# Final group's residual sum moved from GpSimd to the Vector engine, split by batch, with an earlier first replicate on the Tensor engine

A Trainium2 kernel in raw Bass, reviewed for correctness before it was run.

## The reference

~~~python
import numpy as np
import jax
import jax.numpy as jnp
def _softmax(x, axis=-1):
    return jax.nn.softmax(x, axis=axis)
def _gelu(x):
    return jax.nn.gelu(x, approximate=True)
def _silu(x):
    return jax.nn.silu(x)
def _sigmoid(x):
    return jax.nn.sigmoid(x)
def _layernorm(x, axis=-1, eps=1e-05):
    m = jnp.mean(x, axis=axis, keepdims=True)
    v = jnp.var(x, axis=axis, keepdims=True)
    return (x - m) / jnp.sqrt(v + eps)
def _scatter_add(tgt, idx, src, axis=0):
    return tgt.at[idx].add(src)
def _segment_sum(src, seg, n):
    return jax.ops.segment_sum(src, seg, n)
kernel_name = 'mk_adj_ffn_d1_adj_r2_c25afa'
def setup_inputs(seed: int=0):
    np.random.seed(seed)
    _w = jnp.asarray
    def _rec_inputs():
        import jax
        import jax.numpy as jnp
        _gk = jax.random.key(seed)
        x = 7.22e-05 + 1 * jax.random.normal(jax.random.fold_in(_gk, 1), (16, 512, 128), jnp.float32)
        _a = jax.random.bernoulli(jax.random.fold_in(_gk, 2), 0.00390625, (512, 512))
        _a = jnp.logical_or(_a, jnp.swapaxes(_a, -1, -2))
        _a = jnp.logical_or(_a, jnp.eye(512, dtype=bool))
        _af = _a.astype(jnp.float32)
        _af = _af * jax.random.uniform(jax.random.fold_in(_gk, 3), (512, 512), jnp.float32, 0.05, 0.000976562)
        adj = _af
        return (x, adj)
    x, adj = _rec_inputs()
    def _L0_gnn_setup():
        import jax, jax.numpy as jnp
        import numpy as np
        N_STEPS = 8
        SPATIAL_SCALE = 1.0
        key = jax.random.key(seed)
        ks = jax.random.split(key, 6)
        B, N, D = (32, 512, 128)
        x = jax.random.normal(ks[0], (B, N, D), dtype=jnp.float32)
        adj_mx = jax.random.uniform(ks[1], (N, N), dtype=jnp.float32) / N
        alpha_train = jnp.ones((N,), dtype=jnp.float32)
        w = jnp.eye(D, dtype=jnp.float32) + 0.01 * jax.random.normal(ks[2], (D, D), dtype=jnp.float32)
        d = jax.random.uniform(ks[3], (D,), dtype=jnp.float32)
        fc_in_w = jax.random.normal(ks[4], (D, D), dtype=jnp.float32) * (1.0 / np.sqrt(D))
        fc_in_b = jnp.zeros((D,), dtype=jnp.float32)
        return {'x': x, 'adj_mx': adj_mx, 'alpha_train': alpha_train, 'w': w, 'd': d, 'fc_in_w': fc_in_w, 'fc_in_b': fc_in_b, 'vt': 0}
    _L0_gnn_all = _L0_gnn_setup()
    _L0_gnn_in = {k: v for k, v in _L0_gnn_all.items() if k in ('alpha_train', 'w', 'd', 'fc_in_w', 'fc_in_b')}
    del _L0_gnn_all
    def _L0_ffn_setup():
        import jax, jax.numpy as jnp
        import numpy as np
        NUM_EXPERTS = 8
        TOP_K = 2
        B, S, D = (8, 4096, 128)
        def _moe(tokens, router_w, w1, b1, w2, b2):
            N = tokens.shape[0]
            E = router_w.shape[0]
            logits = tokens.astype(jnp.float32) @ router_w.astype(jnp.float32).T
            probs = jax.nn.softmax(logits, axis=-1)
            rw, re = jax.lax.top_k(probs, TOP_K)
            if TOP_K > 1:
                rw = rw / jnp.maximum(rw.sum(-1, keepdims=True), 1e-12)
            rw = rw.astype(tokens.dtype)
            combine = jnp.zeros((N, E), tokens.dtype).at[jnp.arange(N)[:, None], re].set(rw)
            out = tokens
            for e in range(E):
                h = jax.nn.gelu(tokens @ w1[e] + b1[e], approximate=False)
                y = h @ w2[e] + b2[e]
                out = out + combine[:, e:e + 1] * y
            return out
        key = jax.random.key(seed)
        ks = jax.random.split(key, 4)
        scale = 1.0 / np.sqrt(D).astype(np.float32)
        return {'input_embeddings': jax.random.normal(ks[0], (B, S, D), jnp.float32), 'router_w': jax.random.normal(ks[1], (NUM_EXPERTS, D), jnp.float32) * scale, 'w1': jax.random.normal(ks[2], (NUM_EXPERTS, D, D), jnp.float32) * scale, 'b1': jnp.zeros((NUM_EXPERTS, D), jnp.float32), 'w2': jax.random.normal(ks[3], (NUM_EXPERTS, D, D), jnp.float32) * scale, 'b2': jnp.zeros((NUM_EXPERTS, D), jnp.float32)}
    _L0_ffn_all = _L0_ffn_setup()
    _L0_ffn_in = {k: v for k, v in _L0_ffn_all.items() if k in ('router_w', 'w1', 'b1', 'w2', 'b2')}
    del _L0_ffn_all
    return {'x': x, 'adj': adj, 'L0_gnn_alpha_train': _L0_gnn_in['alpha_train'], 'L0_gnn_w': _L0_gnn_in['w'], 'L0_gnn_d': _L0_gnn_in['d'], 'L0_gnn_fc_in_w': _L0_gnn_in['fc_in_w'], 'L0_gnn_fc_in_b': _L0_gnn_in['fc_in_b'], 'L0_ffn_router_w': _L0_ffn_in['router_w'], 'L0_ffn_w1': _L0_ffn_in['w1'], 'L0_ffn_b1': _L0_ffn_in['b1'], 'L0_ffn_w2': _L0_ffn_in['w2'], 'L0_ffn_b2': _L0_ffn_in['b2']}
def reference(x, adj, L0_gnn_alpha_train, L0_gnn_w, L0_gnn_d, L0_gnn_fc_in_w, L0_gnn_fc_in_b, L0_ffn_router_w, L0_ffn_w1, L0_ffn_b1, L0_ffn_w2, L0_ffn_b2):
    import jax
    import jax.numpy as jnp
    def _L0_gnn_ref(x, adj_mx, alpha_train, w, d, fc_in_w, fc_in_b, vt):
        import jax, jax.numpy as jnp
        import numpy as np
        N_STEPS = 8
        SPATIAL_SCALE = 1.0
        x0 = jax.lax.stop_gradient(x)
        h = jnp.einsum('bnd,ed->bne', x, fc_in_w) + fc_in_b
        alph = jax.nn.sigmoid(alpha_train)[:, None]
        d_clamped = jnp.clip(d, 0.0, 1.0)
        w_eff = w * d_clamped @ w.T
        dt = jnp.float32(SPATIAL_SCALE / N_STEPS)
        def euler_step(h, _):
            ax = jnp.einsum('nm,bmd->bnd', adj_mx, h)
            f = alph * 0.5 * (ax - h) + h @ w_eff - h + x0
            return (h + dt * f, None)
        h, _ = jax.lax.scan(euler_step, h, None, length=N_STEPS)
        return h
    def _L0_ffn_ref(input_embeddings, router_w, w1, b1, w2, b2):
        import jax, jax.numpy as jnp
        import numpy as np
        NUM_EXPERTS = 8
        TOP_K = 2
        B, S, D = (8, 4096, 128)
        def _moe(tokens, router_w, w1, b1, w2, b2):
            N = tokens.shape[0]
            E = router_w.shape[0]
            logits = tokens.astype(jnp.float32) @ router_w.astype(jnp.float32).T
            probs = jax.nn.softmax(logits, axis=-1)
            rw, re = jax.lax.top_k(probs, TOP_K)
            if TOP_K > 1:
                rw = rw / jnp.maximum(rw.sum(-1, keepdims=True), 1e-12)
            rw = rw.astype(tokens.dtype)
            combine = jnp.zeros((N, E), tokens.dtype).at[jnp.arange(N)[:, None], re].set(rw)
            out = tokens
            for e in range(E):
                h = jax.nn.gelu(tokens @ w1[e] + b1[e], approximate=False)
                y = h @ w2[e] + b2[e]
                out = out + combine[:, e:e + 1] * y
            return out
        b, s, d = input_embeddings.shape
        tokens = input_embeddings.reshape(b * s, d)
        return _moe(tokens, router_w, w1, b1, w2, b2).reshape(b, s, d)
    x = x + _L0_gnn_ref(_layernorm(x, axis=-1), adj, L0_gnn_alpha_train, L0_gnn_w, L0_gnn_d, L0_gnn_fc_in_w, L0_gnn_fc_in_b, 0)
    x = x + _L0_ffn_ref(_layernorm(x, axis=-1), L0_ffn_router_w, L0_ffn_w1, L0_ffn_b1, L0_ffn_w2, L0_ffn_b2)
    return x
_drawn_inputs = setup_inputs
def setup_inputs(seed=0):
    import zlib
    import numpy as np
    out = dict(_drawn_inputs(seed))
    spreads = {'L0_gnn_alpha_train': (1.0, 0.6),
     'L0_gnn_fc_in_b': (0.0, 0.1),
     'L0_ffn_b1': (0.0, 0.446),
     'L0_ffn_b2': (0.0, 0.307)}
    factors = {'adj': 3.03}
    for name, (base, spread) in spreads.items():
        noise = np.random.default_rng([zlib.crc32(name.encode()), seed]).standard_normal(out[name].shape)
        drawn = base * np.exp(spread * noise) if base else spread * noise
        out[name] = jnp.asarray(drawn.astype(out[name].dtype))
    for name, factor in factors.items():
        out[name] = (out[name] * factor).astype(out[name].dtype)
    return out
~~~

## The kernel before

This version passed the check below.

Parts that the change does not touch are left out, as marked.

~~~python
import concourse.bass as bass
from concourse import mybir
from contextlib import ExitStack
from math import comb as binomial
FP32 = mybir.dt.float32
F32R = mybir.dt.float32r
I32 = mybir.dt.int32
ALU = mybir.AluOpType
ACT = mybir.ActivationFunctionType
AX = mybir.AxisListType
P = 128
STEPS = 8
DT = 1.0 / STEPS
EPS = 1e-5
BABY = 3
LAG = 5
RING = 6
def build(nc, x, adj, alpha, w, d, fc_w, fc_b, router_w, w1, b1, w2, b2, comb_rows, x0_rows, z_rows, res_rows, out):
    B, N, D = x.shape
    E = router_w.shape[0]
    NT = N // P
    GB = 2
    GROUPS = B // GB
    T = NT * GB
    ITEMS = GB * E
    W = GB * D
    C = 2 * E
    R = 32
    H = N // 2
    K = STEPS + 1
    assert D == P and K == BABY * BABY and N == 512
    ctx = ExitStack()
    with ctx:
        def sb(name, shape, dt=FP32):
            return ctx.enter_context(nc.sbuf_tensor(name, shape, dt))
        def sem(name):
            return ctx.enter_context(nc.semaphore(name))
# ... lines 38 to 43 left out
        LT = sb("LT", [P, BABY, 2, NT, N], F32R)
        M = sb("M", [P, 2, BABY, BABY, D], F32R)
# ... lines 46 to 61 left out
        GT = sb("GT", [P, GB, BABY, 2, N], F32R)
        y1s = GT[:, 1].rearrange("p i s n -> p (i s n)")[:, 0:2 * T * D] \
            .rearrange("p (s t b c) -> p s t b c", s=2, t=NT, b=GB)
        Q = sb("Q", [P, BABY, NT, GB, D])
# ... lines 66 to 69 left out
        SK = scr[:, 0]
# ... lines 71 to 112 left out
        bank = [ctx.enter_context(nc.psum_tensor(f"bank{i}", [P, 512], FP32)) for i in range(8)]
# ... lines 114 to 163 left out
        RT_OWN = 17
        MASKED = -3.0e38
        GT_BANK = [3, 2, 0, 1]
        Y1_BANK = [3, 2, 0, 1]
        H8_BANK = [4, 5, 6, 7]
        REP_ITEMS = [0, 2, 6, 8, 14]
        REP_BANK, REP_PE = [3, 7], 6
        Z_SCALE, Z_AT = 5, [8, 10]
        BY_PE = GROUPS - 2
        ROUTE_AT = [0, 1, 3, 4]
        UP_BANK, SUM_BANK = [4, 5, 6], [0, 1]
        X0_BANK, X0_SETUP = [0, 5], [6, 7]
        CREP_BANK, FR_BANK, V2_BANK = [1, 3, 2], [3, 0, 7], 3
        ZT_FIRST = [7, 6]
        ZT_BANK, OT_BANK, LG_BANK = [7, 3], [2, 0], 7
# ... lines 179 to 195 left out
        def _(sp):
            sp.sem_inc(out_add, 1)
            sp.sem_inc(out_stored, 1)
            sp.dma_start(alpha_rows[:, :], alpha.rearrange("(t p) -> t p", p=P)).then_inc(alpha_in, 16)
# ... lines 200 to 206 left out
            def store(h):
                for b in range(GB):
                    sp.wait_ge(out_add, 1 + GB * h + b + 1)
                    sp.dma_start(of_group(out_v, h, b), outs[:, b, :, :]).then_inc(out_stored, 16)
            def store_blocks(h):
                for b in range(GB):
                    sp.wait_ge(out_add, 1 + GB * h + b + 1)
                    for j in range(4):
                        sp.dma_start(out_blocks[bass.ds(h, 1), b, j, :, :, :].rearrange("o q i a -> (o q) i a"),
                                     outs[32 * j:32 * (j + 1), b, :, :].rearrange("p t (i a) -> p (t i) a", a=32)) \
                            .then_inc(out_stored, 16)
            def keep_res(h):
                sp.wait_ge(res_ready, h + 1)
                for b in range(GB):
                    sp.dma_start(res_rows[b].rearrange("(t p) c -> p t c", p=P), res[:, :, b, :]).then_inc(res_kept, 16)
            def blocks_of_res(h):
                sp.wait_ge(res_kept, 32 * h + 32)
# ... lines 224 to 256 left out
            def blocks_of_z(g):
                for b in range(GB):
                    sp.wait_ge(z_ready, GB * g + b + 1)
                    sp.dma_start(z_rows[b].rearrange("(t p) c -> p t c", p=P), z[:, :, b, :]).then_inc(z_kept, 16)
                sp.wait_ge(z_kept, 32 * g)
# ... lines 262 to 267 left out
            def expert_weights(h, g=None, more=False):
# ... lines 269 to 276 left out
                if more:
                    keep_x0(g + 1)
                if g is not None:
                    sp.wait_ge(q_ready, T * g + T)
                else:
                    sp.wait_ge(sc_ready, ITEMS * h)
                sp.wait_ge(comb_stored, 64 * h + 64)
                if g is not None:
                    replicate(h, 0, 2, 0, 0)
                    if more:
# ... lines 287 to 289 left out
                replicate(h, 2, 2, 0, 6)
                if g is not None:
                    sp.wait_ge(h8_mm, NT * g + NT)
                replicate(h, 3, 6, 1, 0)
# ... lines 294 to 300 left out
            next_x(2)
            with sp.Fori(1, GROUPS - 2) as g:
                expert_weights(g - 1, g, True)
                next_x(g + 2)
                blocks_of_z(g)
                store_blocks(g - 1)
            for g in range(GROUPS - 2, GROUPS):
                expert_weights(g - 1, g, g < GROUPS - 1)
                if g < GROUPS - 1:
                    blocks_of_z(g)
                    store_blocks(g - 1)
            expert_weights(GROUPS - 1)
            for h in range(GROUPS - 2, GROUPS):
                store(h)
            sp.wait_ge(out_stored, 1 + 128 * BY_PE + 32 * (GROUPS - BY_PE))
        @block.gpsimd
        def _(pool):
# ... lines 318 to 326 left out
            def variance(n, g):
# ... lines 328 to 330 left out
                nc.gpsimd.tensor_tensor(mv[:, n, 0:3:2, :].rearrange("p k t -> p t k"), bn[:, n, :, 1:3],
                                        bn[:, n, :, 4:6], ALU.add).then_inc(ln_sums[n], 1)
                pool.wait_ge(ln_sums[n], 3 * g + 1)
                nc.gpsimd.tensor_tensor(mv[:, n, 0, :], mv[:, n, 0, :], nhalf[:, :], ALU.mult)
                nc.gpsimd.tensor_scalar(mv[:, n, 2, :], mv[:, n, 2, :], 1.0 / D, EPS, ALU.mult, ALU.add)
                nc.gpsimd.tensor_scalar(ve[:, n, :], mv[:, n, 1, :], 0.25, None, ALU.mult).then_inc(ln_sums[n], 1)
                pool.wait_ge(ln_sums[n], 3 * g + 2)
                nc.gpsimd.tensor_tensor(mv[:, n, 1, :], mv[:, n, 1, :], ve[:, n, :], ALU.mult).then_inc(ln_sums[n], 1)
                pool.wait_ge(ln_sums[n], 3 * g + 3)
                nc.gpsimd.tensor_tensor(ve[:, n, :], mv[:, n, 1, :], mv[:, n, 2, :], ALU.add).then_inc(ln_ve[n], 1)
            def inverse_root(n, g):
                variance(n, g)
                pool.wait_ge(ln_ve[n], g + 1)
                nc.gpsimd.tensor_tensor(rstd[:, n, :], ve[:, n, :], nhalf[:, :], ALU.pow).then_inc(ln_rstd[n], 1)
                pool.wait_ge(ln_rstd[n], 2 * g + 1)
                nc.gpsimd.tensor_tensor(shift[:, n, :], mv[:, n, 0, :], rstd[:, n, :], ALU.mult).then_inc(ln_rstd[n], 1)
            def turned_out(h, b):
                pool.wait_ge(resq_in, 64 * h + 64)
                pool.wait_ge(y_turned, GB * h + b + 1)
                turned = outs[:, b, :, :].rearrange("p t c -> p (t c)")
                nc.gpsimd.tensor_tensor(turned, turned, resq[:, b, :], ALU.add).then_inc(out_add, 1)
            def residual(h):
                pool.wait_ge(z_ready, GB * h + GB)
                if isinstance(h, int) and h > BY_PE:
                    pool.wait_ge(out_add, 1 + GB * h)
                elif isinstance(h, int):
                    pool.wait_ge(res_kept, 32 * h)
                else:
                    pool.wait_ge(out_add, 1 + GB * h)
                nc.gpsimd.tensor_tensor(res, x1, z, ALU.add).then_inc(res_ready, 1)
            inverse_root(0, 0)
            def iteration(g, first=False, final=False):
                if not first:
                    residual(g - 1)
                if not final:
                    inverse_root(0, g + 1)
                inverse_root(1, g)
                if not first and not final:
                    for b in range(GB):
                        turned_out(g - 1, b)
            iteration(0, first=True)
            with pool.Fori(1, GROUPS - 1) as g:
                iteration(g)
            iteration(GROUPS - 1, final=True)
            residual(GROUPS - 1)
        @block.scalar
        def _(act):
            def high(dst, src):
                return nc.scalar.activation(dst, src, ACT.Copy)
            act.wait_ge(cols_ready, 1)
            nc.scalar.activation(node[:, 0, :], cols[:, A_COL:A_COL + NT], ACT.Exp, scale=-1.0).then_inc(sig_exp, 1)
            def scale_x0(g):
                act.wait_ge(ln_rstd[0], 2 * g + 2)
                for t in range(T):
                    last = nc.scalar.activation(x0[:, t // GB, t % GB, :], xn[:, t // GB, t % GB, :], ACT.Identity,
                                                bias=shift[:, 0, t:t + 1], scale=rstd[:, 0, t:t + 1])
                last.then_inc(x0_ready, 1)
            def high_x0(g):
                act.wait_ge(x0_ready, g + 1)
                for b in range(GB):
                    high(x0s[:, 0, :, b], x0[:, :, b]).then_inc(x0_hi, 1)
            def copy_x(g):
                act.wait_ge(x0_ready, g + 1)
                if not (isinstance(g, int) and g == 0):
                    act.wait_ge(xq_ready, g)
                high(xg[:, :, :, :], xn[:, :, :, :]).then_inc(xg_copied, 1)
            def high_x0t(g, banks=X0_BANK):
                for b in range(GB):
                    act.wait_ge(x0t_mm, GB * g + b + 1)
                    high(GT[:, b, 0, 0, :], bank[banks[b]][:, :]).then_inc(x0t_hi, 1)
            def high_turned(g):
                for b in range(GB):
                    act.wait_ge(x0_turned, GB * (g - 2) + b + 1)
                    high(GT[:, b, 0, 0, :], x0t[:, b, :]).then_inc(x0t_hi, 1)
            def high_gt(g, k, turn):
                act.wait_ge(gt_mm, 2 * GB * g + turn + 1)
                high(GT[:, k // 2, 1 + k % 2, 0, :], bank[GT_BANK[k]][:, :]).then_inc(gt_hi, 1)
            def high_lt(k, tiles=range(NT)):
# ... lines 409 to 457 left out
            def scale_z(g, b, t):
                if t == 0:
                    act.wait_ge(ln_rstd[1], 2 * g + 2)
                k = GB * t + b
                last = nc.scalar.activation(z[:, t, b, :], x1[:, t, b, :], ACT.Identity,
                                            bias=shift[:, 1, k:k + 1], scale=rstd[:, 1, k:k + 1])
                if t == NT - 1:
                    last.then_inc(z_ready, 1)
            def item_high(h, i):
                act.wait_ge(sc_ready, ITEMS * h + i + 1)
# ... lines 468 to 470 left out
            def experts(h, g=None, more=False):
                for i in range(ITEMS):
# ... lines 473 to 476 left out
                    nc.scalar.activation(hid[:, i % 2, :], bank[UP_BANK[i % 3]][:, :], ACT.Gelu,
                                         bias=cols[:, B1_COL + e:B1_COL + e + 1]).then_inc(gelu_done, 1)
                    if i == 1 and g is None:
                        copy_comb(h)
                    if i >= 1:
                        item_high(h, i - 1)
                    if Z_SCALE < i <= Z_SCALE + NT and g is not None:
                        scale_z(g, 1, i - Z_SCALE - 1)
                    if i - 1 in Z_AT and g is not None and not more:
                        high_z(1, Z_AT.index(i - 1))
                    if i == ITEMS - 4 and not more:
                        copy_sum(h, 0)
                item_high(h, ITEMS - 1)
                if more:
                    high_turned(g + 1)
                if g is not None and not more:
                    route_tanh(g)
                if not more:
# ... lines 495 to 498 left out
            def iteration(g, first=False, final=False):
# ... lines 500 to 515 left out
                if first:
# ... lines 517 to 521 left out
                    high_gt(g + 1, 2, 2)
                else:
                    experts(g - 1, g, not final)
                    if not final:
                        for k in range(3):
                            high_gt(g + 1, k, k)
            iteration(0, first=True)
            with act.Fori(1, GROUPS - 1) as g:
                iteration(g)
            iteration(GROUPS - 1, final=True)
            experts(GROUPS - 1)
        @block.vector
        def _(dve):
# ... lines 535 to 545 left out
            def normalise(n, dst, src, t):
                return v.tensor_scalar(dst[:, t // GB, t % GB, :], src[:, t // GB, t % GB, :],
                                       mv[:, n, 0, t:t + 1], rstd[:, n, t:t + 1], ALU.add, ALU.mult)
            def scale_first_x0():
                dve.wait_ge(ln_rstd[0], 1)
# ... lines 551 to 553 left out
            def scale_z(g, b, half):
                if b == 0 and half == 0:
                    dve.wait_ge(ln_rstd[1], 2 * g + 2)
                for t in (2 * half, 2 * half + 1):
                    last = normalise(1, z, x1, GB * t + b)
                if half == 1:
                    last.then_inc(z_ready, 1)
            own = [0]
            def step(ins):
# ... lines 563 to 596 left out
            v.tensor_scalar(node[:, 3, :], node[:, 2, :], DT * 0.5, None, ALU.mult).then_inc(node_ready, 1)
            step(v.tensor_scalar(node[:, 0, :], node[:, 2, :], -DT * 0.5, 1.0 - DT, ALU.mult, ALU.add))
            dve.wait_ge(pool_const, 1)
            def diagonal(t):
                dve.wait_ge(adj_scaled, t + 1)
                diag = Lnat[:, t, t * P:(t + 1) * P]
                v.scalar_tensor_tensor(out=diag, in0=ident[:, :], scalar=node[:, 0, t:t + 1],
                                       in1=diag, op0=ALU.mult, op1=ALU.add).then_inc(lnat_ready, 1)
            def low_natural(t):
                dve.wait_ge(lnat_hi, t + 1)
# ... lines 607 to 625 left out
            v.tensor_scalar(ident_dt, ident[:, :], DT, None, ALU.mult)
            v.tensor_scalar(ones[:, :], ident[:, :], 0.0, 1.0, ALU.mult, ALU.add).then_inc(ones_ready, 1)
            scale_first_x0()
            power_out(1, 2, 1, bank[3])
            low_lt(1, [1])
            for t in range(2):
                v.tensor_reduce(node[:, 4, t:t + 1], Lnat[:, t, :], AX.X, ALU.add)
            power_out(2, 3, 2, bank[3])
            for b in range(GB):
                low_x0(0, b)
            low_lt(1, [2])
            for t in range(2, NT):
                last = v.tensor_reduce(node[:, 4, t:t + 1], Lnat[:, t, :], AX.X, ALU.add)
            last.then_inc(lnat_summed, 1)
            power_out(3, 5, 4, bank[1])
            def sum_powers(i):
                for k in range(STEPS - i):
                    last = v.scalar_tensor_tensor(out=SK[:, k, :], in0=Rp[:, i - 1, :], scalar=DT * binomial(k + i, i),
                                                  in1=ident_dt if i == 1 else SK[:, k, :],
                                                  op0=ALU.mult, op1=ALU.add)
                step(last)
            def evacuate_crep(c):
# ... lines 648 to 665 left out
            both = ident[:, 0:2 * R].rearrange("p (k r) -> p k r", r=R)
            v.tensor_tensor(pick[:, :, :], both[:, :, 0:E], both[:, :, E:2 * E], ALU.add)
            v.tensor_reduce(quarters[:, :, :], ident[:, :].rearrange("p (b h r) -> p b h r", b=GB, r=R), AX.X, ALU.add)
            first = P - R
            v.tensor_scalar(rts[:, 0:first], ident[:, 0:first], 0.0, None, ALU.mult)
# ... lines 671 to 673 left out
            for c in range(BABY):
                dve.wait_ge(fr_mm, c + 1)
                for r in range(BABY):
                    k = STEPS - (BABY * c + r)
                    src = bank[FR_BANK[c]][:, r * D:(r + 1) * D]
                    if k == STEPS:
                        last = v.tensor_copy(SK[:, k, :], src)
                    else:
                        last = v.scalar_tensor_tensor(out=SK[:, k, :], in0=src, scalar=float(binomial(STEPS, k)),
                                                      in1=ident_dt if k == STEPS - 1 else SK[:, k, :],
                                                      op0=ALU.mult, op1=ALU.add)
                last.then_inc(m_sum, 1)
                if c == 0:
                    low_lt(2, [0])
                else:
                    low_gt(0, 2 * c - 1, 1 + c)
            for b in range(GB):
# ... lines 691 to 694 left out
            def bias_term(i):
                cj = crep.rearrange("p (j i) c -> p j i c", i=BABY)
                for t in range(NT):
                    last = v.scalar_tensor_tensor(out=bias[:, t], in0=cj[:, :, i, :], scalar=node[:, 3 + i, t:t + 1],
                                                  in1=cj[:, :, 0, :] if i == 1 else bias[:, t],
                                                  op0=ALU.mult, op1=ALU.add)
                step(last)
            dve.wait_ge(crep_ready, BABY)
# ... lines 703 to 707 left out
            dve.wait_ge(v2_read, 1)
            step(v.tensor_reduce(node[:, 5, :], v2_diag, AX.X, ALU.add))
            low_lt(2, [2])
            bias_term(2)
# ... lines 712 to 715 left out
            def split_b2():
# ... lines 717 to 719 left out
                step(v.tensor_copy(b2_top.bitcast(F32R), b2_raw[:, 0]))
                step(v.tensor_tensor(b2_top, b2_top, b2_high, ALU.add))
                for b in range(GB):
                    for half in range(2):
# ... lines 724 to 732 left out
            def route_start(h):
                dve.wait_ge(lg_mm, h + 1)
                routed(h, 1, v.transpose(lgT[:, :, :].rearrange("p t r -> p (t r)"), bank[LG_BANK][:, 0:H]))
                lg = lgT[:, :, 0:C].rearrange("p t (s e) -> p t e s", s=2)
                routed(h, 2, v.tensor_reduce(rt[:, 2], lg, AX.X, ALU.add))
                routed(h, 3, v.tensor_reduce(rm[:, 0, :], rt[:, 2], AX.X, ALU.max))
                routed(h, 4, v.tensor_tensor(rt[:, 0], rt[:, 2], per_token(0), ALU.subtract))
            def route_on(h, part):
                if part == 0:
# ... lines 742 to 745 left out
                    routed(h, 8, v.scalar_tensor_tensor(out=rt[:, 1], in0=rt[:, 3], scalar=MASKED, in1=rt[:, 0],
                                                        op0=ALU.mult, op1=ALU.add))
                    v.tensor_reduce(rm[:, 3, :], rt[:, 1], AX.X, ALU.max).then_inc(rt_pre, 1)
                elif part == 1:
                    dve.wait_ge(rt_pre, h + 1)
                    routed(h, 9, v.tensor_tensor(rt[:, 2], rt[:, 1], per_token(3), ALU.subtract))
                    routed(h, 10, v.scalar_tensor_tensor(out=rt[:, 5], in0=rt[:, 2], scalar=0.0, in1=rank[:, :, :],
                                                        op0=ALU.is_equal, op1=ALU.mult))
                    routed(h, 11, v.tensor_reduce(rm[:, 2, :], rt[:, 5], AX.X, ALU.max))
                    v.tensor_tensor(rt[:, 4], rt[:, 5], per_token(2), ALU.is_equal).then_inc(rt_own, 1)
                elif part == 2:
                    dve.wait_ge(rt_tanh, h + 1)
                    v.tensor_scalar(rm[:, 5, :], rm[:, 4, :], -0.5, 0.5, ALU.mult, ALU.add)
                    routed(h, 13, v.tensor_scalar(rm[:, 6, :], rm[:, 4, :], 0.5, 0.5, ALU.mult, ALU.add))
                    v.tensor_tensor(rt[:, 0], rt[:, 3], per_token(5), ALU.mult)
                    routed(h, 14, v.tensor_tensor(rt[:, 5], rt[:, 4], per_token(6), ALU.mult))
                else:
                    routed(h, 15, v.tensor_tensor(cc[:, :, 3, :], rt[:, 0], rt[:, 5], ALU.add))
                    routed(h, 16, v.tensor_copy(cc[:, :, 0:4:2, :].bitcast(F32R), twice(cc[:, :, 3, :])))
                    routed(h, 17, v.tensor_tensor(cc[:, :, 1, :], cc[:, :, 3, :], cc[:, :, 0, :], ALU.subtract))
                    if not (isinstance(h, int) and h == 0):
                        dve.wait_ge(comb_stored, 64 * h)
                        dve.wait_ge(ct_high, h)
                    v.transpose(comb_out[:, :], cc[:, :, :, :].rearrange("p t k e -> p (t k e)")).then_inc(comb_ready, 1)
            def low_z(g, b, banks=ZT_BANK):
                dve.wait_ge(zt_hi, GB * g + b + 1)
                last = banks is ZT_BANK
                low(zt_part(1, b, last), bank[banks[b]][:, :], zt_part(0, b, last)).then_inc(zt_lo, 1)
            def turn_z(g, b):
                dve.wait_ge(zq_in[b], 64 * g)
                v.transpose(zt[:, b, :], zq[:, b, :]).then_inc(z_turned, 1)
            def low_turned_z(g, b):
                dve.wait_ge(zt_hi, GB * g + b + 1)
                low(zt_part(1, b), zt[:, b, :], zt_part(0, b)).then_inc(zt_lo, 1)
            def add_out(h, b):
                dve.wait_ge(ot_mm, GB * (h - BY_PE) + b + 1)
                dve.wait_ge(res_ready, h + 1)
                dve.wait_ge(out_stored, 1 + 128 * BY_PE + 32 * (h - BY_PE))
                v.tensor_tensor(outs[:, b, :, :], bank[OT_BANK[b]][:, :].rearrange("p (t c) -> p t c", c=D),
                                res[:, :, b, :], ALU.add).then_inc(out_add, 1)
            def turn_y(h, b):
                dve.wait_ge(down_mm, ITEMS * h + E * (b + 1))
                dve.wait_ge(out_stored, 1 + 128 * h)
                v.transpose(outs[:, b, :, :].rearrange("p t c -> p (t c)"), bank[SUM_BANK[b]][:, :]).then_inc(y_turned, 1)
            def scale_item(h, i, by_pe):
                dve.wait_ge(gelu_done, ITEMS * h + i + 1)
                if by_pe:
                    dve.wait_ge(rep_mm, i + 1)
                elif i in REP_ITEMS:
                    dve.wait_ge(rep_in[REP_ITEMS.index(i)], 16 * h + 16)
                if i >= 3:
                    wait_low(dve, h, i - 3)
                v.tensor_tensor(scaled[:, i % 3, :], hid[:, i % 2, :], bank[REP_BANK[i % 2]][:, :] if by_pe else rep(i),
                                ALU.mult).then_inc(sc_ready, 1)
            def item_low(h, i):
                dve.wait_ge(sc_hi, ITEMS * h + i + 1)
                low(scs[:, i % RING, 1, :], scaled[:, i % 3, :], scs[:, i % RING, 0, :]).then_inc(sc_lo, 1)
            def experts(h, g=None, more=False):
                for i in range(ITEMS):
                    scale_item(h, i, g is None and i < REP_PE)
                    if i == 0 and g is None:
                        add_out(h - 1, 1)
                    if i >= 1:
                        item_low(h, i - 1)
                    if i == ITEMS - 2 and g is not None and not more:
                        route_start(g)
                    if i == ITEMS - 1 and g is not None and not more:
                        route_on(g, 0)
                    if Z_SCALE <= i < Z_SCALE + 2 and g is not None:
                        scale_z(g, 0, i - Z_SCALE)
                    if i - 1 in Z_AT and g is not None and not more:
                        low_z(g, Z_AT.index(i - 1))
                item_low(h, ITEMS - 1)
                if more:
                    for b in range(GB):
                        turn_z(g, b)
                    for b in range(GB):
                        low_turned(g + 1, b)
                    turn_y(h, 0)
                    for b in range(GB):
                        low_turned_z(g, b)
                    low_gt(g + 1, 0, 0)
                elif g is not None:
                    for part in range(1, 4):
                        route_on(g, part)
                if more:
                    turn_y(h, 1)
                else:
                    add_out(h, 0)
                    if g is None:
                        add_out(h, 1)
                if more:
                    low_gt(g + 1, 1, 1)
                    low_gt(g + 1, 2, 2)
                    route_start(g)
            def iteration(g, first=False, final=False):
                if not first and not final:
                    norm_x_stats(g + 1, 0)
                if not first:
                    low_gt(g, 3, 3)
                if not first and not final:
                    norm_x_stats(g + 1, 1)
                def low_y2(p):
                    dve.wait_ge(y2_hi, 2 * g + p + 1)
                    low(y2s[:, 1, 2 * p:2 * p + 2], Q[:, 2, 2 * p:2 * p + 2],
                        y2s[:, 0, 2 * p:2 * p + 2]).then_inc(y2_lo, 1)
                if not first:
                    dve.wait_ge(res_ready, g)
                for i in range(T):
                    b, t = q_tile(i)
                    dve.wait_ge(q_mm, T * g + i + 1)
                    src = bank[GT_BANK[i % 4]][:, 0:BABY * D].rearrange("p (j c) -> p j c", c=D)
                    v.tensor_tensor(Q[:, :, t, b, :], src, bias[:, t], ALU.add).then_inc(q_ready, 1)
                    if not first and i in ROUTE_AT:
                        route_on(g - 1, ROUTE_AT.index(i))
                    if first and i in (1, 3):
                        low_weights(i // 2)
                    if i == T - 3:
                        low_y2(0)
                    if not final and i == T - 2:
                        low_x0(g + 1, 0)
                low_y2(1)
                if not final:
                    low_x0(g + 1, 1)
                def low_y1(t):
                    dve.wait_ge(y1_hi, NT * g + t + 1)
                    low(y1s[:, 1, t], y1[:, t], y1s[:, 0, t]).then_inc(y1_lo, 1)
                for t in range(NT):
# ... lines 874 to 876 left out
                    v.tensor_tensor(y1[:, t], bank[Y1_BANK[t]][:, 0:W].rearrange("p (b c) -> p b c", c=D),
                                    Q[:, 1, t], ALU.add).then_inc(y1_add, 1)
                    if t >= 1:
                        low_y1(t - 1)
                low_y1(NT - 1)
                dve.wait_ge(xg_copied, g + 1)
                dve.wait_ge(q_ready, T * g + T)
                v.tensor_tensor(Q[:, 0], Q[:, 0], xg[:, :, :, :], ALU.add).then_inc(xq_ready, 1)
                if not first and not final:
                    for b in range(GB):
                        turn_x0(g + 1, b)
                def x1_stats(t):
                    dve.wait_ge(x1_add, NT * g + t + 1)
                    for b in range(GB):
                        ln_stats(1, g, x1, GB * t + b)
                dve.wait_ge(xq_ready, g + 1)
                if not first:
                    dve.wait_ge(ln_rstd[1], 2 * g)
                for t in range(NT):
                    dve.wait_ge(h8_mm, NT * g + t + 1)
                    v.tensor_tensor(x1[:, t], bank[H8_BANK[t]][:, 0:W].rearrange("p (b c) -> p b c", c=D),
                                    Q[:, 0, t], ALU.add).then_inc(x1_add, 1)
                    if t >= 1:
                        x1_stats(t - 1)
                x1_stats(NT - 1)
                if first:
# ... lines 903 to 913 left out
                    route_start(g)
                else:
                    experts(g - 1, g, not final)
            iteration(0, first=True)
            with dve.Fori(1, GROUPS - 1) as g:
                iteration(g)
            iteration(GROUPS - 1, final=True)
            experts(GROUPS - 1)
        @block.tensor
        def _(pe):
# ... lines 924 to 1033 left out
                            last = pe.matmul(bank[LG_BANK][:, 0:H], rts[:, first:first + P],
                                             zt_part(s, b, final)[:, half * H:(half + 1) * H],
                                             start=(b + half + s == 0), stop=(b + half + s == 3))
                last.then_inc(lg_mm, 1)
            def transpose_z(g, b, banks=ZT_BANK):
                pe.wait_ge(z_ready, GB * g + b + 1)
                for t in range(NT):
                    last = pe.transpose(bank[banks[b]][:, t * P:(t + 1) * P], z[:, t, b, :], ident[:, :])
                last.then_inc(zt_mm, 1)
            def transpose_out(h, b):
                pe.wait_ge(yt_copied, GB * (h - BY_PE) + b + 1)
                for t in range(NT):
                    last = pe.transpose(bank[OT_BANK[b]][:, t * P:(t + 1) * P], yT[:, t * P:(t + 1) * P], ident[:, :])
                last.then_inc(ot_mm, 1)
            def replicate(h, i):
                if i >= 2:
                    pe.wait_ge(sc_ready, ITEMS * h + i - 1)
                for half in range(2):
                    last = pe.matmul(bank[REP_BANK[i % 2]][:, half * H:(half + 1) * H],
                                     pick[:, half, i:i + 1].to_broadcast([P, P]), combT[:, :], start=True, stop=True)
                last.then_inc(rep_mm, 1)
            def experts(h, g=None, more=False):
                for s in range(ITEMS + LAG):
                    if s < ITEMS:
                        b, e = s // E, s % E
                        if s >= 3:
                            pe.wait_ge(gelu_done, ITEMS * h + s - 2)
                        elif g is not None:
                            pe.wait_ge(x1_add, NT * g + s + 1)
                        mm3(bank[UP_BANK[s % 3]][:, :], w1s[:, 0, e, :], w1s[:, 1, e, :],
                            zt_part(0, b, g is None), zt_part(1, b, g is None), True, True).then_inc(up_mm, 1)
                        if s == 1 and g is None:
                            transpose_out(h - 1, 1)
                        if s == 3 and g is None:
                            pe.wait_ge(ct_high, h + 1)
                            replicate(h, 0)
                        if 3 <= s < REP_PE + 2 and g is None:
                            replicate(h, s - 2)
                    i = s - LAG
                    if i >= 0:
                        b, e = i // E, i % E
                        pe.wait_ge(sc_hi, ITEMS * h + i + 1)
                        if i == 0 and g is None:
                            pe.wait_ge(out_add, 1 + GB * h)
                        for k in range(2):
                            pe.matmul(bank[SUM_BANK[b]][:, :], w2s[:, k, e, :], scs[:, i % RING, 0, :],
                                      start=(e == 0 and k == 0), stop=False)
                        if e == 0:
                            for half in range(2):
                                pe.matmul(bank[SUM_BANK[b]][:, half * H:(half + 1) * H], b2s[:, b, half, :], combT[:, :],
                                          start=False, stop=False)
                        wait_low(pe, h, i)
                        pe.matmul(bank[SUM_BANK[b]][:, :], w2s[:, 0, e, :], scs[:, i % RING, 1, :],
                                  start=False, stop=(e == E - 1)).then_inc(down_mm, 1)
                    if s in Z_AT and g is not None and not more:
                        transpose_z(g, Z_AT.index(s))
                    if s == ITEMS - 1 and not more:
                        transpose_out(h, 0)
                    if s == ITEMS - 2 and g is not None and not more:
                        logits(g, True)
                    if s >= ITEMS and more:
                        if s == ITEMS:
                            pe.wait_ge(x0_lo, GB * (g + 1) + GB)
                        if s < ITEMS + NT:
                            nodes_product_tile(0, s - ITEMS)
                if more:
                    nodes_product(1)
# ... lines 1101 to 1103 left out
                    pe.wait_ge(y_turned, GB * h + GB)
                elif g is None:
                    transpose_out(h, 1)
            def iteration(g, first=False, final=False):
                if not first:
                    nodes_product(3)
                else:
                    pe.wait_ge(m_lo, 1)
                    pe.wait_ge(v2_read, 1)
                for i in range(T):
                    b, t = q_tile(i)
                    if i in (0, 2):
                        pe.wait_ge(gt_lo, 2 * GB * g + (2 * GB if first else 2 * b + 2))
                        pe.wait_ge(x0t_lo, GB * g + b + 1)
                    if i >= 4:
# ... lines 1119 to 1135 left out
                if first:
                    pe.wait_ge(x0_ready, g + 2)
                    transpose_x0(0)
                    pe.wait_ge(x1_add, NT * g + 2)
                    transpose_x0(1)
                    pe.wait_ge(x0_lo, GB * (g + 2))
# ... lines 1142 to 1148 left out
                    logits(g)
                else:
                    experts(g - 1, g, not final)
            iteration(0, first=True)
            with pe.Fori(1, GROUPS - 1) as g:
                iteration(g)
            iteration(GROUPS - 1, final=True)
            experts(GROUPS - 1)
_INS = ['x', 'adj', 'L0_gnn_alpha_train', 'L0_gnn_w', 'L0_gnn_d', 'L0_gnn_fc_in_w', 'L0_gnn_fc_in_b',
        'L0_ffn_router_w', 'L0_ffn_w1', 'L0_ffn_b1', 'L0_ffn_w2', 'L0_ffn_b2']
def kernel(**inputs):
# ... lines 1160 to 1165 left out
    for name in _INS:
        a = _np.ascontiguousarray(inputs[name])
        arrays[f"in_{name}_dram"] = a
        args.append(nc.dram_tensor(f"in_{name}_dram", a.shape, _mybir.dt.from_np(a.dtype), kind="ExternalInput").ap())
    shape = arrays["in_x_dram"].shape
    E, (B, N) = inputs["L0_ffn_router_w"].shape[0], shape[0:2]
    args.append(nc.dram_tensor("comb_rows", (B // 2, 2, E, N), _mybir.dt.float32, kind="Internal").ap())
    args.append(nc.dram_tensor("x0_rows", (2, N, shape[2]), _mybir.dt.float32, kind="Internal").ap())
    args.append(nc.dram_tensor("z_rows", (2, N, shape[2]), _mybir.dt.float32, kind="Internal").ap())
    args.append(nc.dram_tensor("res_rows", (2, N, shape[2]), _mybir.dt.float32, kind="Internal").ap())
    args.append(nc.dram_tensor("out_0_dram", shape, _mybir.dt.float32, kind="ExternalOutput").ap())
# ... lines 1177 to 1180 left out
~~~

## The change

The last group's residual `x1 + z` used to run on GpSimd as one full-tile add, gated on both outputs of the previous group. It now runs on VectorE in two halves. Half b=0 runs as soon as `add_out(6, 0)` has released its part of `res`, and half b=1 runs just before the last `add_out`. In the closing expert pass the Tensor engine also issues the first gate replication one slot earlier, so the first `scale_item` can start sooner.

~~~diff
--- before.py
+++ after.py
@@ -371,9 +371,8 @@
             iteration(0, first=True)
             with pool.Fori(1, GROUPS - 1) as g:
                 iteration(g)
             iteration(GROUPS - 1, final=True)
-            residual(GROUPS - 1)
         @block.scalar
         def _(act):
             def high(dst, src):
                 return nc.scalar.activation(dst, src, ACT.Copy)
@@ -778,12 +777,17 @@
                 dve.wait_ge(zt_hi, GB * g + b + 1)
                 low(zt_part(1, b), zt[:, b, :], zt_part(0, b)).then_inc(zt_lo, 1)
             def add_out(h, b):
                 dve.wait_ge(ot_mm, GB * (h - BY_PE) + b + 1)
-                dve.wait_ge(res_ready, h + 1)
+                dve.wait_ge(res_ready, h + 1 + (b if h == GROUPS - 1 else 0))
                 dve.wait_ge(out_stored, 1 + 128 * BY_PE + 32 * (h - BY_PE))
                 v.tensor_tensor(outs[:, b, :, :], bank[OT_BANK[b]][:, :].rearrange("p (t c) -> p t c", c=D),
                                 res[:, :, b, :], ALU.add).then_inc(out_add, 1)
+            def last_residual(h, b):
+                dve.wait_ge(z_ready, GB * h + b + 1)
+                dve.wait_ge(out_add, 1 + GB * (h - 1) + b + 1)
+                dve.wait_ge(x1_add, NT * h + NT)
+                v.tensor_tensor(res[:, :, b, :], x1[:, :, b, :], z[:, :, b, :], ALU.add).then_inc(res_ready, 1)
             def turn_y(h, b):
                 dve.wait_ge(down_mm, ITEMS * h + E * (b + 1))
                 dve.wait_ge(out_stored, 1 + 128 * h)
                 v.transpose(outs[:, b, :, :].rearrange("p t c -> p (t c)"), bank[SUM_BANK[b]][:, :]).then_inc(y_turned, 1)
@@ -832,9 +836,12 @@
                     turn_y(h, 1)
                 else:
                     add_out(h, 0)
                     if g is None:
+                        last_residual(h, 1)
                         add_out(h, 1)
+                    else:
+                        last_residual(g, 0)
                 if more:
                     low_gt(g + 1, 1, 1)
                     low_gt(g + 1, 2, 2)
                     route_start(g)
@@ -1063,9 +1070,9 @@
                         mm3(bank[UP_BANK[s % 3]][:, :], w1s[:, 0, e, :], w1s[:, 1, e, :],
                             zt_part(0, b, g is None), zt_part(1, b, g is None), True, True).then_inc(up_mm, 1)
                         if s == 1 and g is None:
                             transpose_out(h - 1, 1)
-                        if s == 3 and g is None:
+                        if s == 2 and g is None:
                             pe.wait_ge(ct_high, h + 1)
                             replicate(h, 0)
                         if 3 <= s < REP_PE + 2 and g is None:
                             replicate(h, s - 2)
~~~

## The check

The check is the build for the chip, then a run in the instruction-level simulator with its race detector on. The run must end, and the outputs must be finite and agree with the reference within bounds. The ways it can end:

A. it passes
B. a data race: two accesses to the same memory (SBUF, PSUM or DRAM) that nothing orders, a PSUM bank conflict among them
C. a semaphore race: a wait that different increments can meet, or an increment or clear that is not ordered with a wait and can change what the wait sees
D. deadlock or hang: instructions wait on each other for ever, whether the build finds the cycle, the simulator stops, or the run times out
E. NaN or inf turns up in an output or on the way
F. wrong values: finite, but they differ from the reference by more than the check allows
G. a read of memory that was never written or still holds another tile's data, or an access out of bounds
H. the build refuses the kernel: no space, an operand or instruction that the hardware rules do not allow, or a check of the builder such as low-precision accumulation
I. the chip stops the program with an error

## The review, before the run

Constants: GROUPS=8, GB=2, BY_PE=6, ITEMS=16, NT=4. `experts` runs with `more=False` only as `experts(6, 7)` and `experts(7)`. The group indices there are plain integers, so `h == GROUPS - 1` is decided at build time.

**`res_ready`.** This is the riskiest count, since two engines now increment it.
- Pool runs `residual(0)` to `residual(6)`, giving 7. VectorE's `last_residual(7, 0)` makes 8 and `last_residual(7, 1)` makes 9.
- VectorE cannot raise it to 8 before Pool's seventh increment, because `add_out(6, 0)` comes first and waits for 7.
- `add_out(6, 1)` waits for 7, `add_out(7, 0)` for 8 and `add_out(7, 1)` for 9. Each matches the half it reads.
- `iteration(7)` still waits for 7. The `keep_res` wait is for h+1 with h at most 5. The old total was 8, so no unseen wait can need more than that.

**`res` reuse.**
- `last_residual(7, 0)` overwrites `res[:, :, 0, :]`, last read by `add_out(6, 0)`. Its `out_add` wait is 1+12+0+1 = 14: one from SP, twelve from `turned_out` for h=0..5, one from `add_out(6, 0)`.
- `last_residual(7, 1)` waits for 15, which is `add_out(6, 1)`, issued at i=0 of `experts(7)`. Both producers come earlier in the same queue, so neither wait can hang.
- `add_out(6, 1)` reads only b=1, so the early b=0 write does not disturb it.
- The DMA reads of `res` finished before `residual(6)`, which waits `res_kept` 192. VectorE inherits that order through `res_ready` 7.
- The same-engine read after write is covered by the `res_ready` waits in `add_out`.

**`z` and `x1`.**
- The `x1_add` wait is 4·7+4 = 32, the full total.
- `z_ready` reaches 14 over groups 0..6. For group 7, VectorE adds one at i=6 and ScalarE adds one at i=9.
- Could ScalarE supply number 15 first? Before its last `scale_z` it has passed `item_high(6, 8)`, which needs `scale_item(6, 8)`. VectorE issues that after its own `z_ready` increment, so 15 is VectorE's and 16 is ScalarE's. `transpose_z` already relied on this order.
- `z` and `x1` are now read at the very end of `experts(7)`. No later iteration writes them. `yT`, `outs`, `scs` and `scaled` are already written in `experts(6)`, before the old GpSimd add read `z` and `x1`, so a harmful alias would have shown before.

**Earlier `replicate(7, 0)`.**
- It writes bank 3, last used by `transpose_z(7, 1)` and read by `high_z` and `low_z`. The closing logits consume that result on PE before `experts(7)`. The `ct_high` wait for 8 also follows `comb_ready` 8, which VectorE raises after `low_z`.
- Bank 7 is still written by `replicate(7, 1)` at s=3, after the same wait, so `route_start`'s read of `LG_BANK` is over.
- Deadlock test: `ct_high` 8 comes from `copy_comb(7)` at ScalarE i=1. That needs up-products 0 and 1, both issued before s=2, and `comb_ready` 8 from `experts(6, 7)`. `copy_comb` precedes `item_high(7, 0)`, the first step needing `scale_item(7, 0)` and hence `rep_mm`. There is no cycle.
- Items 1 to 5 are still replicated at s=3..7, so the `rep_mm` counts hold. `combT` is not rewritten afterwards.
- `scaled[:, 0]` is safe. PE passed `wait_low` for item 15 of `experts(6)` before signalling `rep_mm`.

**Stores.** `add_out(7, b)` needs `out_stored` 1+768+32 = 801, which is both stores of group 6. They depend on `out_add` 14 and 15, both raised before `add_out(7, 0)`. The final wait for 833 is unchanged.

**Operands and numerics.** VectorE computes in fp32, as the Trainium skill's "VectorE: DVE Perf Modes" says, and the same two terms are added. Nothing uninitialised is read.

Least trust: the two-engine order behind `z_ready` 15, and the hidden body of `copy_comb`, whose waits must not depend on PE's s=3.

Chances: A 90%, B 4%, C 2%, D 2%, E 0.3%, F 1%, G 0.3%, H 0.3%, I 0.1%.
Forecast: A

## The result

The version passed the check.

## An earlier try

An earlier version of this change failed with a data race:

~~~text
RaceCondition: Single-core race (core 0)
WRITE(scr) without proper synchronization with prior op READ(scr) which is DVE instruction #977, but this WRITE is only synchronized with DVE instructions through #975.
Prior Instruction I-2005 : DVE TensorTensor wait:S[out_stored]>=769 out=[dt.float32@outs_set:[[1024, 128], [1, 512]]] in=[dt.float32@bank2_set:[[512, 128], [1, 512]], dt.float32@scr_set+1152:[[2304, 128], [256, 4], [1, 128]]] op=AluOpType.add  update:S[out_add]++1
Current Instruction I-2008 : DVE TensorTensor wait:S[x1_add]>=32 out=[dt.float32@scr_set+1152:[[2304, 128], [256, 4], [1, 128]]] in=[dt.float32@Q_set:[[3072, 128], [256, 4], [1, 128]], dt.float32@scr_set:[[2304, 128], [256, 4], [1, 128]]] op=AluOpType.add  update:S[res_ready]++1
~~~

From that version to this one:

~~~diff
--- before.py
+++ after.py
@@ -778,18 +778,19 @@
                 low(zt_part(1, b), zt[:, b, :], zt_part(0, b)).then_inc(zt_lo, 1)
             def add_out(h, b):
                 dve.wait_ge(ot_mm, GB * (h - BY_PE) + b + 1)
                 dve.wait_ge(res_ready, h + 1 + (b if h == GROUPS - 1 else 0))
                 dve.wait_ge(out_stored, 1 + 128 * BY_PE + 32 * (h - BY_PE))
                 v.tensor_tensor(outs[:, b, :, :], bank[OT_BANK[b]][:, :].rearrange("p (t c) -> p t c", c=D),
                                 res[:, :, b, :], ALU.add).then_inc(out_add, 1)
             def last_residual(h, b):
                 dve.wait_ge(z_ready, GB * h + b + 1)
+                dve.wait_ge(out_add, 1 + GB * (h - 1) + b + 1)
                 dve.wait_ge(x1_add, NT * h + NT)
                 v.tensor_tensor(res[:, :, b, :], x1[:, :, b, :], z[:, :, b, :], ALU.add).then_inc(res_ready, 1)
             def turn_y(h, b):
                 dve.wait_ge(down_mm, ITEMS * h + E * (b + 1))
                 dve.wait_ge(out_stored, 1 + 128 * h)
                 v.transpose(outs[:, b, :, :].rearrange("p t c -> p (t c)"), bank[SUM_BANK[b]][:, :]).then_inc(y_turned, 1)
             def scale_item(h, i, by_pe):
                 dve.wait_ge(gelu_done, ITEMS * h + i + 1)
                 if by_pe:
~~~

## Which parts matter

Each of these was run through the same check:

- the change without its part at lines 375 to 375 (from `residual(GROUPS - 1)`) of the kernel before: failed with a data race ("RaceCondition: Single-core race (core 0) / READ(scr) without proper synchronization with prior op WRITE(scr) which is Pool instruction #175, but this READ is only synchronized with Pool instructions through #174. / Prior Instruction I-522 :  PL TensorTensor wait:S[out_add]>=15 out=[dt.float32@scr_set+1152:[[2304, 128], [1, 1024]]] in=[dt.float32@Q_set:[[3072, 128], [1, 1024]], dt.float32@scr_set:[[2304, 128], [1, 1024]]] op=AluOpType.add  update:S[res_ready]++1")
- the change without its part at lines 782 to 782 (from `dve.wait_ge(res_ready, h + 1)`) of the kernel before: failed with a data race ("RaceCondition: Single-core race (core 0) / READ(scr) without proper synchronization with prior op WRITE(scr) which is DVE instruction #1013, but this READ is only synchronized with DVE instructions through #1011. / Prior Instruction I-2107 : DVE TensorTensor wait:S[x1_add]>=32 out=[dt.float32@scr_set+1280:[[2304, 128], [256, 4], [1, 128]]] in=[dt.float32@Q_set+128:[[3072, 128], [256, 4], [1, 128]], dt.float32@scr_set+128:[[2304, 128], [256, 4], [1, 128]]] op=AluOpType.add  update:S[res_ready]++1")

## Why

The version passes because the last group's residual has one writer, each read of `res` waits for the exact half it uses, and each overwrite waits for the previous reader.

**Overwriting `res` half 0.** `add_out(6, 0)` reads it and `last_residual(7, 0)` follows on the same engine. The order comes from `dve.wait_ge(out_add, 1 + GB * (h - 1) + b + 1)`, which is 14 for h=7, b=0. That is one increment from SP, twelve from `turned_out` for h=0..5 and one from `add_out(6, 0)`.

The thirteen others come first. `add_out(6, 0)` waits for `out_stored` 769, which takes every store of h=0..5, and the last of those stores waits for `out_add` 13.

The earlier try lacked this line and raced. The prior read there waits `out_stored`>=769 (1 + 768 + 0, so h=6), takes `bank2` (`OT_BANK[0]`) and reads `scr_set+1152`. The write behind it is printed with `x1_add`>=32 (in the code a `z_ready` wait stands before that) and was "only synchronized with DVE instructions through #975". Program order on VectorE therefore did not satisfy the detector.

**Reading each half.** VectorE's two adds raise `res_ready` from Pool's 7 to 8 and 9. `dve.wait_ge(res_ready, h + 1 + (b if h == GROUPS - 1 else 0))` asks for 8 and then 9.

With the old `h + 1`, both reads ask for 8, which the first half already supplies. That run raced on the write at `scr_set+1280`, which is half 1 (1152 + 128). The reader is not printed. `add_out(7, 1)` is the printed code that reads that half after that write.

**One writer.** With `residual(GROUPS - 1)` kept on Pool, `res` has two writers and `res_ready` goes to 10. Pool's full-tile add (`out_add`>=15) then raced with a read. VectorE's own increments can meet a wait for 8 without Pool's. The tool does not print the reader; among the printed code, `add_out(7, b)` reads `res` at that stage.

**Inputs.** The traces put the three regions apart: `x1` at the start of `Q`, `z` at the start of `scr`, `res` from `scr+1152`. `x1_add` 32 is the full total of 4·8.

For `z_ready` 15, ScalarE increments at i=9 only after `item_high(6, 8)`, which needs `scale_item(6, 8)`. VectorE issues that after its own increment at i=6. So 15 means half 0 and 16 means half 1. Shifting either engine's `scale_z` slot could break this (not run).

**The earlier replicate.** On PE, the up-products for s=0, 1 and 2 precede `pe.wait_ge(ct_high, h + 1)` at s=2. ScalarE calls `copy_comb(h)` at i=1 after two gelus, and before any `item_high` that needs `rep_mm`. The `comb_ready` increment comes from VectorE's `route_on(7, 3)`, ahead of its first `scale_item(7, 0)`.

Bank 3's readers are also earlier: `low_z(7, 1)` precedes `route_on(7, 3)` on VectorE. The body of `copy_comb` is left out above, so the pass, not the printed code, closes that link.

**Not settled.** No run isolates the s=2 move or shows that it shortens anything. No run shown removes the waits on `z_ready` and `x1_add`, so whether each is strictly needed is open. Nor does one try `last_residual(g, 0)` at another place.

## On a chip

A simulator pass does not say whether either move saves time on a chip; no timing is shown. The Trainium skill's "VectorE: DVE Perf Modes" reports same-engine reads after writes going stale without a semaphore, which supports the `res_ready` waits. For the write-after-read that the `out_add` wait guards, only the simulator's detector is shown.

## The review in hindsight

The forecast was right. Two steps decided it. The first gave each half of `res` its own count: "`add_out(7, 0)` for 8 and `add_out(7, 1)` for 9. Each matches the half it reads." The second worked the overwrite out as "1+12+0+1 = 14". The run with the old `h + 1` wait and the earlier try without the `out_add` wait both raced at exactly these places.

The review also saw that two engines now increment `res_ready`, and it checked that Pool's seven come first.

"Least trust" went to `z_ready` 15 and the hidden body of `copy_comb`, and neither gave trouble. The failing runs shown are of other versions and concern `res`, whose count the review had called the riskiest. One small omission: the review checked that the `out_add` wait is met but did not say that the version would race without it. An adjacent read and write on the same in-order engine is where a reader is most tempted to think a wait superfluous.

## What to carry to other kernels

When work moves onto the engine that also consumes its result, list every dependency that used to cross engines and check that a semaphore wait or an explicit drain on the new engine covers each one. Here a missing write-after-read wait and a missing read-after-write count both raced, although all the instructions sat on one queue. When one producer is split into halves, raise the consumers' counts half by half, and check that the increments can arrive in no other order. Remove the old producer in the same change: here its extra write raced and its extra increment blurred the count.
